# A change to a kernel

A Trainium2 kernel in Tile. Each change is traced through the code before it is run; then its result is given, and at the end why.

## The inputs

The reference program's inputs, by name, type and shape:

~~~text
L0_attn_a_x: float32 [4, 512, 128]
L0_attn_a_q_w: float32 [16, 64, 128]
L0_attn_a_q_b: float32 [16, 1, 64]
L0_attn_a_k_w: float32 [16, 64, 128]
L0_attn_a_k_b: float32 [16, 1, 64]
L0_attn_a_v_w: float32 [16, 64, 128]
L0_attn_a_v_b: float32 [16, 1, 64]
L0_attn_a_l_w: float32 [128, 1024]
L0_attn_a_l_b: float32 [1, 128]
L0_attn_b_w_attn: float32 [384, 128]
L0_attn_b_w_proj: float32 [128, 128]
L0_ffn_Wr: float32 [128, 16]
L0_ffn_Wg: float32 [16, 128, 64]
L0_ffn_Wu: float32 [16, 128, 64]
L0_ffn_Wd: float32 [16, 64, 128]
L0_ffn_Sg: float32 [128, 128]
L0_ffn_Su: float32 [128, 128]
L0_ffn_Sd: float32 [128, 128]
L1_attn_a_slope_rate: float32 [8, 1, 1]
L1_attn_a_qkvu_w: float32 [512, 128]
L1_attn_a_qkvu_b: float32 [512]
L1_attn_a_out_w: float32 [128, 128]
L1_attn_a_out_b: float32 [128]
L1_attn_a_theta: float32 [8, 1, 16]
L1_attn_b_w_norm_in: float32 [128]
L1_attn_b_w_norm_out: float32 [128]
L1_attn_b_router_w1: float32 [128, 64]
L1_attn_b_router_w2: float32 [64, 3]
L1_attn_b_router_b2: float32 [3]
L1_attn_b_ttt_w1: float32 [128, 32]
L1_attn_b_ttt_b1: float32 [32]
L1_attn_b_ttt_w2: float32 [32, 32]
L1_attn_b_ttt_b2: float32 [32]
L1_attn_b_lambdas: float32 [8]
L1_attn_b_slr_wq1: float32 [128, 32]
L1_attn_b_slr_wq2: float32 [128, 32]
L1_attn_b_slr_wk1: float32 [128, 32]
L1_attn_b_slr_wk2: float32 [128, 32]
L1_attn_b_slr_wv: float32 [128, 32]
L1_attn_b_slr_wo: float32 [32, 128]
L1_attn_b_slr_lam: float32 []
L1_attn_b_landmarks: float32 [64, 128]
L1_attn_b_mix_w: float32 [256, 128]
L1_attn_b_bus_compress: float32 [128, 128]
L1_attn_b_bus_expand: float32 [128, 128]
L1_attn_b_bus_publish: float32 [128, 128]
L1_ffn_W1: float32 [512, 128]
L1_ffn_b1: float32 [512]
L1_ffn_W2: float32 [128, 512]
L1_ffn_b2: float32 [128]
L2_attn_a_Wq: float32 [128, 128]
L2_attn_a_bq: float32 [128]
L2_attn_a_Wk: float32 [128, 128]
L2_attn_a_bk: float32 [128]
L2_attn_a_Wv: float32 [128, 128]
L2_attn_a_bv: float32 [128]
L2_attn_a_Wo: float32 [128, 128]
L2_attn_a_bo: float32 [128]
L2_attn_a_beta: float32 [1]
L2_attn_b_in_proj_w: float32 [512, 128]
L2_attn_b_conv_w: float32 [256, 4]
L2_attn_b_conv_b: float32 [256]
L2_attn_b_x_proj_w: float32 [96, 256]
L2_attn_b_dt_proj_w: float32 [256, 64]
L2_attn_b_dt_proj_b: float32 [256]
L2_attn_b_A_log: float32 [256, 16]
L2_attn_b_D: float32 [256]
L2_attn_b_out_proj_w: float32 [128, 256]
L2_ffn_gate_w: float32 [8, 128]
L2_ffn_gate_b: float32 [8]
L2_ffn_w1: float32 [8, 128, 176]
L2_ffn_b1: float32 [8, 176]
L2_ffn_w3: float32 [8, 128, 176]
L2_ffn_b3: float32 [8, 176]
L2_ffn_w2: float32 [8, 176, 128]
L2_ffn_b2: float32 [8, 128]
L2_ffn_sw1: float32 [128, 176]
L2_ffn_sb1: float32 [176]
L2_ffn_sw3: float32 [128, 176]
L2_ffn_sb3: float32 [176]
L2_ffn_sw2: float32 [176, 128]
L2_ffn_sb2: float32 [128]
L3_attn_a_qkv_w: float32 [128, 384]
L3_attn_a_qkv_b: float32 [384]
L3_attn_a_out_w: float32 [128, 128]
L3_attn_a_out_b: float32 [128]
L3_attn_b_in_proj_w: float32 [128, 512]
L3_attn_b_conv_w: float32 [256, 1, 4]
L3_attn_b_conv_b: float32 [256]
L3_attn_b_x_proj_w: float32 [256, 96]
L3_attn_b_dt_proj_w: float32 [64, 256]
L3_attn_b_dt_proj_b: float32 [256]
L3_attn_b_A_log: float32 [256, 16]
L3_attn_b_D_param: float32 [256]
L3_attn_b_out_proj_w: float32 [256, 128]
L3_ffn_wf: float32 [128, 128]
L3_ffn_uf: float32 [128, 128]
L3_ffn_bf: float32 [128]
L3_ffn_wi: float32 [128, 128]
L3_ffn_ui: float32 [128, 128]
L3_ffn_bi: float32 [128]
L3_ffn_wc: float32 [128, 128]
L3_ffn_uc: float32 [128, 128]
L3_ffn_bc: float32 [128]
L3_ffn_wo: float32 [128, 128]
L3_ffn_uo: float32 [128, 128]
L3_ffn_bo: float32 [128]
L3_ffn_in_c: float32 [128]
~~~

## The kernel

This version passes the check below. Parts that the changes do not touch are left out, as marked.

~~~python
from contextlib import ExitStack
import numpy as np
import concourse.bacc as bacc
import concourse.bass as bass
import concourse.tile as tile
from concourse import mybir
from concourse.bass_utils import run_bass_kernel_spmd
from concourse.masks import make_identity
F32 = mybir.dt.float32
AF = mybir.ActivationFunctionType
ALU = mybir.AluOpType
AX = mybir.AxisListType
PSUM = bass.MemoryType.PSUM
DRAM = bass.MemoryType.DRAM
P = 128
B, S, D = 4, 512, 128
NT = B * S
# ... lines 18 to 26 left out
        self.at = {}
# ... lines 28 to 35 left out
        self.at[name] = (group, off, a.shape)
# ... lines 37 to 91 left out
    for n, at in (("q", 0), ("k", 128)):
# ... lines 93 to 99 left out
    for n, at in (("q", 0), ("k", 128)):
# ... lines 101 to 208 left out
class Net:
    def __init__(self, ctx, tc, pk, dram):
# ... lines 211 to 219 left out
        self.xT = cp.tile([P, NT], F32, name="xT")
        self.final = self.ahead = False
        self.extra = ()
        x_in = dram["x"].rearrange("b (j p) d -> p (b j) d", p=P)
        for b in range(B):
            nc.sync.dma_start(self.x[:, CB * b : CB * b + CB], x_in[:, CB * b : CB * b + CB])
        self.w, self.dram = {}, dram
# ... lines 227 to 242 left out
        for n, v in (("1e-5", 1e-5), ("1e-6", 1e-6), ("f32", 1.1920929e-07)):
            self.eps[n] = cp.tile([P, 1], F32, name="eps" + n.replace("-", "_"))
            nc.gpsimd.memset(self.eps[n], v)
        self.primed = cp.tile([P, 1], F32, name="primed")
    def load(self, pool, *groups):
        for g in groups:
            a = self.dram["w_" + g]
            self.w[g] = pool.tile([P, a.shape[1]], F32, name="w_" + g)
            self.nc.sync.dma_start(self.w[g], a)
    def load_rows(self, pool, part):
        a = self.dram[part]
# ... lines 254 to 266 left out
    def mm(self, out, lhsT, rhs, start=True, stop=True, pin=False):
        i = self.nc.tensor.matmul(out, lhsT, rhs, start=start, stop=stop)
        if pin:
            self.tc.keep_in_program_order(i)
    def tr(self, out, in_, pin=True):
# ... lines 272 to 277 left out
    def transposed(self, pp, tag, outT, tok, pin=False):
        ps = pp.tile([P, CB, P], F32, tag=tag, name="ps_tr")
        for j in range(CB):
            self.tr(ps[:, j], tok[:, j], pin)
        i = self.nc.scalar.copy(outT, ps.rearrange("p j t -> p (j t)"))
# ... lines 283 to 301 left out
    def centred(self, b, keep=lambda i: i):
        for c in range(CB * b, CB * b + CB):
            i = self.nc.vector.tensor_scalar(
# ... lines 305 to 308 left out
                ALU.subtract,
# ... lines 310 to 334 left out
    def bias_x(self, b, bias):
        xb = self.x[:, CB * b : CB * b + CB]
        bb = self.row(bias).unsqueeze(1).to_broadcast([P, CB, D])
        self.nc.gpsimd.tensor_tensor(xb, xb, bb, ALU.add)
    def add_to_x(self, b, ps, keep=lambda i: i):
        xb = self.x[:, CB * b : CB * b + CB]
        keep(self.nc.vector.tensor_tensor(xb, xb, ps, ALU.add))
        self.moments(b, keep)
    def top2(self, sp, p, probs, n):
# ... lines 344 to 348 left out
        for _ in range(2):
# ... lines 350 to 360 left out
    def softmax_tok(self, sp, logits, n):
# ... lines 362 to 366 left out
        nc.vector.tensor_tensor(e, logits, m.unsqueeze(2).to_broadcast(shape), ALU.subtract)
# ... lines 368 to 373 left out
    def L0a(self):
# ... lines 375 to 380 left out
        ):
# ... lines 382 to 387 left out
            def query(m):
                b, pr = divmod(m, 8)
                ps = pp.tile([P, S], F32, tag="mm", name="ps_q")
# ... lines 391 to 393 left out
            def key(m):
                b, pr = divmod(m, 8)
                ps = pp.tile([P, S], F32, tag="mm", name="ps_k")
# ... lines 397 to 399 left out
            def value(b, c):
                if c == 0:
                    v[b] = rp.tile([P, CB, 1024], F32, tag="v", name="v", bufs=2)
                j, h = divmod(c, 2)
                hs = slice(h * 512, h * 512 + 512)
                at = b * S + j * P
                ps = pp.tile([P, S], F32, tag="mm", name="ps_v")
                self.mm(ps, xT[:, at : at + P], vw[:, hs], pin=True)
                nc.vector.tensor_tensor(v[b][:, j, hs], ps, vb[:, hs], ALU.add)
            def scores(n):
                m, j = divmod(n, CB)
# ... lines 411 to 427 left out
                if j == CB - 1:
                    b, pr = divmod(m, 8)
# ... lines 430 to 437 left out
            def sums(n):
                m, j = divmod(n, CB)
# ... lines 440 to 457 left out
                po = pp.tile([P, D], F32, tag="mm", name="ps_o")
# ... lines 459 to 492 left out
    def experts(
        self, pools, NH, last, weighed, n, wide, gates, hidden, w2, rest, bias=False
    ):
        nc, tc = self.nc, self.tc
        sp, rp, pp, dp = pools
# ... lines 498 to 504 left out
        dram = dp.tile([n, NT], F32, name="dram")
        hc, po, wt = {}, {}, {}
        plan = Plan()
        def turn(b):
            bs = slice(b * S, b * S + S)
            self.transposed(pp, "u", cwT[:, bs], cw[:, CB * b : CB * b + CB], pin=True)
            nc.sync.dma_start(dram[:, bs], cwT[off : off + n, bs])
        def fetch(b, k):
            f0, f1 = 4 * k * P, min(4 * k + 4, weighed) * P
            wt[b, k] = rp.tile([P, 4, S], F32, name="wt", bufs=2 if bias else 3)
            while f0 < f1:
                e, r = f0 // wide, f0 // P
                to = min((e + 1) * wide, (r + 1) * P)
                nc.sync.dma_start(
                    wt[b, k][f0 % P : f0 % P + to - f0, r - 4 * k],
                    dram[e : e + 1, b * S : b * S + S].to_broadcast([to - f0, S]),
# ... lines 521 to 534 left out
                po[b] = pp.tile([P, CB, D], F32, tag="mm", name="ps_o")
# ... lines 536 to 557 left out
        for b in range(B):
            at = max(NH * b - 9, 2)
            if b > 0:
                plan.at(at, gates, b, cw[:, CB * b : CB * b + CB, off : off + n])
# ... lines 562 to 566 left out
        gates(0, cw[:, :CB, off : off + n])
        for m in range(NH * B + 4):
            if m < NH * B:
                b, k = divmod(m, NH)
# ... lines 571 to 576 left out
    def L0f(self):
        nc, tc = self.nc, self.tc
        with (
# ... lines 580 to 582 left out
            tc.tile_pool(name="l0f_d", bufs=1, space=DRAM) as dp,
        ):
            xT, rest = self.norm(pp)
            wg, wu, wd = self.W("f0_Wg"), self.W("f0_Wu"), self.W("f0_Wd")
            def gates(b, cw):
# ... lines 588 to 594 left out
            def hidden(b, m, hc):
                xb, cs = xT[:, b * S : b * S + S], slice(m * P, m * P + P)
                pg = pp.tile([P, S], F32, tag="mm", name="ps_g")
                self.mm(pg, wg[:, cs], xb, pin=True)
                pu = pp.tile([P, S], F32, tag="u", name="ps_u")
                self.mm(pu, wu[:, cs], xb, pin=True)
                sg = rp.tile([P, S], F32, name="sg")
                nc.scalar.activation(sg, pg, AF.Silu)
                nc.vector.tensor_tensor(hc[:, m], sg, pu, ALU.mult)
            self.experts((sp, rp, pp, dp), 9, P, 8, 16, 64, gates, hidden, wd, rest)
    def L0b(self):
# ... lines 606 to 609 left out
        with ExitStack() as es:
# ... lines 611 to 616 left out
            def bank(name, shape=(P, S)):
                return pp.tile(list(shape), F32, tag="mm", name=name)
# ... lines 619 to 655 left out
            steps = [(b, g, j) for b in range(B) for g in range(4) for j in (3, 2, 1, 0)]
            imp, ez = {}, {}
            def weights(n):
                b, g, j = steps[n]
                w = (j + 1) * P
                sc = [bank("ps_s") for _ in range(4)]
# ... lines 662 to 695 left out
            def importance(n):
                b, g, j = steps[n]
# ... lines 698 to 710 left out
            def choose(half):
# ... lines 712 to 721 left out
                for _ in range((DROP + 7) // 8):
                    yield
# ... lines 724 to 757 left out
            for g in range(4):
                project_q(0, g, bank("ps_qk"))
                project_k(0, g, bank("ps_qk"))
                for h, f in enumerate((project_q, project_k)):
# ... lines 762 to 766 left out
            for n in range(64 + 3):
# ... lines 768 to 784 left out
                next(choice, None)
            for _ in choice:
                pass
            choice = choose(1)
            def into_q(n):
                b, g, _ = split(n)
# ... lines 791 to 798 left out
            def values(b):
# ... lines 800 to 803 left out
                nc.scalar.copy(
# ... lines 805 to 817 left out
            def gather(n):
# ... lines 819 to 830 left out
                if j == CB - 1:
                    ot = rp.tile([P, S], F32, tag="ot", name="ot", bufs=2)
                    keep(nc.scalar.copy(ot, po[g]))
                    ots[n] = ot
            def divide(n):
                b, g, _ = split(n)
# ... lines 837 to 857 left out
            def project(b):
                px = bank("ps_x", (P, CB, D))
                for j in range(CB):
                    self.mm(
                        px[:, j], oTs[b][:, j * P : j * P + P], self.W("b0_pw"), pin=True
                    )
                self.add_to_x(b, px)
# ... lines 865 to 867 left out
            for a in range(64):
# ... lines 869 to 882 left out
                if a % 16 == 15:
                    plan.at(m + 13, turn, a // 16)
                    plan.at(m + 18, project, a // 16)
            plan.at(4 * (4 - AHEAD) + 4, into_q, 3)
            for m in range(len(stream) + 20):
                plan.run(m)
                if m < len(stream):
                    f, n, i = stream[m]
                    f(n, i)
                    if f is largest and i == 3:
                        next(choice, None)
    def ahead_of_L1a(self):
# ... lines 895 to 913 left out
        def angles(g):
# ... lines 915 to 921 left out
            nc.vector.tensor_scalar(kf, kf, MAGIC, MAGIC, ALU.add, ALU.subtract)
# ... lines 923 to 961 left out
    def L1a(self):
        nc, tc = self.nc, self.tc
        with ExitStack() as es:
# ... lines 965 to 977 left out
            def features(b, n, g):
                ps = pp.tile([P, S], F32, tag="mm", name="ps_qk")
# ... lines 980 to 983 left out
                keep(nc.scalar.activation(t, ps, AF.Silu, bias=self.W(f"a1_{n}b")[:, g : g + 1]))
# ... lines 985 to 987 left out
                ps = pp.tile([P, CB, 8, 16], F32, tag="mm", name="ps_v")
# ... lines 989 to 999 left out
            def gate(b):
                u[b] = rp.tile([P, 2, S], F32, name="u")
                for g in range(2):
                    ps = pp.tile([P, S], F32, tag="mm", name="ps_u")
                    self.mm(
                        ps,
                        self.W("a1_uw")[:, g * P : g * P + P],
                        xT[:, b * S : b * S + S],
                        pin=True,
                    )
                    keep(
                        nc.scalar.activation(
                            u[b][:, g], ps, AF.Identity, bias=self.W("a1_ub")[:, g : g + 1]
                        )
                    )
            def keys(b):
                kt[b] = rp.tile([P, 2, CB, P], F32, name="kt", bufs=1)
                for g in range(2):
                    ps = pp.tile([P, CB, P], F32, tag="mm", name="ps_tb")
                    for j in range(CB):
                        self.tr(ps[:, j], qk["k", g, b][:, j * P : j * P + P])
                    keep(nc.scalar.copy(kt[b][:, g], ps))
            def products(b):
                ps_st[b] = pp.tile([P, 2, CB, 4, 16], F32, tag="mm", name="ps_st")
# ... lines 1024 to 1059 left out
            def within(b, g):
                sc = [pp.tile([P, 2, S], F32, tag="sc", name="ps_s") for _ in range(2)]
# ... lines 1062 to 1106 left out
            def output(b):
                pm = pp.tile([P, CB], F32, tag="mm", name="ps_m")
# ... lines 1109 to 1124 left out
                px = pp.tile([P, CB, D], F32, tag="mm", name="ps_x")
# ... lines 1126 to 1136 left out
                xb = self.x[:, CB * b : CB * b + CB]
                for j in range(CB):
                    nc.vector.scalar_tensor_tensor(
                        xb[:, j], px[:, j], rs[:, j : j + 1], xb[:, j], ALU.mult, ALU.add
# ... lines 1141 to 1143 left out
            self.prime(AF.Silu)
# ... lines 1145 to 1149 left out
            gate(0)
            turned(1)
            turned(2)
            for b in range(B):
# ... lines 1154 to 1163 left out
                if b == 0:
                    self.normed(B - 1, B)
                    self.prime(AF.Silu)
# ... lines 1167 to 1171 left out
                if b + 1 < B:
# ... lines 1173 to 1175 left out
                    gate(b + 1)
# ... lines 1177 to 1181 left out
                    self.ternary(f"w{b + 1}", pp.tile([P, 1], F32, tag="mm", name="ps_w"))
# ... lines 1183 to 1186 left out
    def ternary(self, n, ps):
        nc = self.nc
        w, t, h = self.W("f1_" + n), self.tern[:, :512], self.tern[:, 512:]
        nc.vector.tensor_reduce(h, w, AX.X, ALU.add, apply_absolute_value=True)
        self.mm(ps, self.ones, h, pin=True)
# ... lines 1192 to 1194 left out
        nc.vector.scalar_tensor_tensor(w, w, h, t, ALU.is_gt, ALU.subtract)
    def L1f(self):
        nc, tc = self.nc, self.tc
        w1, w2 = self.W("f1_w1"), self.W("f1_w2")
# ... lines 1199 to 1202 left out
        ):
            xT, rest = self.norm(pp, self.there)
            for b in range(B):
                self.bias_x(b, "f1_b2")
                h = rp.tile([P, 4, S], F32, name="h")
                for m in range(4):
                    ps = pp.tile([P, S], F32, tag="mm", name="ps_h")
                    self.mm(ps, w1[:, m * P : m * P + P], xT[:, b * S : b * S + S])
# ... lines 1211 to 1229 left out
        nc.vector.tensor_reduce(m, ps, AX.X, ALU.max, negate=True)
        nc.vector.tensor_scalar(m, m, scale, None, ALU.mult)
        nc.scalar.activation(out, ps, AF.Exp, bias=m, scale=scale, accum_out=z)
        nc.vector.reciprocal(z, z)
        nc.vector.tensor_scalar(out, out, z, None, ALU.mult)
    def L1b(self):
# ... lines 1236 to 1241 left out
        ):
            def bank(name, shape, tag="mm", bufs=2):
                return pp.tile(shape, F32, tag=tag, name=name, bufs=bufs)
# ... lines 1245 to 1256 left out
            def centred(out, b, k, eng):
                for c in range(CB * b, CB * b + CB):
                    i = eng.tensor_scalar(
# ... lines 1260 to 1263 left out
                        ALU.subtract,
# ... lines 1265 to 1285 left out
            q, k, v, ema, a, aT, cT, mixed, y, t = ({} for _ in range(10))
            def project(b):
                bs = slice(b * S, b * S + S)
                ps = bank("ps_q", [64, S])
                self.mm(ps, self.W("b1_q"), xT[:, bs], pin=True)
                q[b] = rp.tile([64, S], F32, name="q")
                nc.scalar.mul(q[b], ps, SC)
                ps = bank("ps_k", [64, S])
                self.mm(ps, self.W("b1_k"), xT[:, bs], pin=True)
                k[b] = rp.tile([64, S], F32, name="k")
                nc.vector.tensor_copy(k[b], ps)
# ... lines 1297 to 1309 left out
            def score(n):
                b, j = divmod(n, CB)
# ... lines 1312 to 1329 left out
                nc.vector.scalar_tensor_tensor(
                    a[n], ps[:, 0], z[:, 0:1], e, ALU.mult, ALU.subtract
                )
            def turn_scores(n):
                b, j = divmod(n, CB)
# ... lines 1335 to 1339 left out
                nc.scalar.copy(aT[b][:, :, j * P : j * P + P], ps)
            def context(b):
# ... lines 1342 to 1345 left out
                nc.scalar.copy(cT[b], ps)
# ... lines 1347 to 1357 left out
            def out(b):
# ... lines 1359 to 1369 left out
                nc.scalar.copy(y[b], ps)
# ... lines 1371 to 1373 left out
            def finish(b0):
                m2 = ms[:, CB * b0 : CB * b0 + 2 * CB]
                self.rsqrt(m2, m2, "f32", scale=1.0 / D)
                for b in (b0, b0 + 1):
# ... lines 1378 to 1399 left out
                    xb = self.x[:, CB * b : CB * b + CB]
                    nc.gpsimd.tensor_tensor(xb, xb, y[b], ALU.add)
# ... lines 1402 to 1455 left out
            for b in range(B):
                if b + 1 < B:
                    plan.at(CB * b + 2, project, b + 1)
# ... lines 1459 to 1467 left out
            project(0)
# ... lines 1469 to 1484 left out
            for b in range(B):
# ... lines 1486 to 1489 left out
                xb = self.x[:, CB * b : CB * b + CB]
                nc.vector.scalar_tensor_tensor(
                    xb, ps.unsqueeze(1).to_broadcast([P, CB, D]), 0.1, xb, ALU.mult, ALU.add
                )
                self.moments(b)
    def L2a(self):
# ... lines 1496 to 1501 left out
        ):
            def bank(name, tag, bufs=1, shape=(P, S)):
                return pp.tile(list(shape), F32, tag=tag, name=name, bufs=bufs)
            ident = self.ident
            wd = sp.tile([P, 2, P], F32, name="wd")
            be = sp.tile([P, 2], F32, name="be")
# ... lines 1508 to 1510 left out
            for m, n in enumerate("qk"):
                nc.gpsimd.tensor_tensor(
                    wd[:, m], self.W(f"a2_{n}ow"), self.W(f"a2_{n}w"), ALU.subtract
                )
                nc.vector.tensor_tensor(
                    bd[:, m, 0:1], self.W(f"a2_{n}ob"), self.W(f"a2_{n}b"), ALU.subtract
# ... lines 1517 to 1534 left out
            def project(b):
                xb = xT[:, b * S : b * S + S]
                for m, n in enumerate("qk"):
                    ps = bank("ps_d", "mm", 2)
                    self.mm(ps, wd[:, m], xb, pin=True)
                    for o in range(2):
                        t = rp.tile([P, S], F32, tag=f"{n}{o}", name="p" + n)
                        nc.scalar.activation(
                            t, ps, AF.Sigmoid, bias=bd[:, m, o : o + 1], scale=be[:, o : o + 1]
                        )
                        a[n, o, b] = t
                ps = bank("ps_v", "mm", 2)
                self.mm(ps, self.W("a2_vw"), xb, pin=True)
                a["v", b] = rp.tile([P, S], F32, name="v")
                nc.scalar.activation(a["v", b], ps, AF.Identity, bias=self.W("a2_vb"))
# ... lines 1550 to 1577 left out
            def divide(b):
# ... lines 1579 to 1584 left out
                nc.scalar.copy(r, ps[:, :, :H])
# ... lines 1586 to 1591 left out
            project(0)
            rest()
            past(0)
            project(1)
            for b in range(B):
# ... lines 1597 to 1600 left out
                if b + 2 < B:
                    project(b + 2)
                divide(b)
                output(b)
    def L2f(self):
        nc, tc = self.nc, self.tc
        NH = 13
        with (
# ... lines 1609 to 1611 left out
            tc.tile_pool(name="l2f_d", bufs=1, space=DRAM) as dp,
        ):
            xT, rest = self.norm(pp)
            w1, w3, w2 = self.W("f2_w1"), self.W("f2_w3"), self.W("f2_w2")
            b1, b3 = self.W("f2_b1"), self.W("f2_b3")
            def gates(b, cw):
# ... lines 1618 to 1627 left out
            def hidden(b, m, hc):
                n = P if m < NH - 1 else 48
                xb, cs = xT[:, b * S : b * S + S], slice(m * P, m * P + n)
                p1 = pp.tile([P, S], F32, tag="mm", name="ps_1")
                self.mm(p1[:n], w1[:, cs], xb, pin=True)
                p3 = pp.tile([P, S], F32, tag="u", name="ps_3")
                self.mm(p3[:n], w3[:, cs], xb, pin=True)
# ... lines 1635 to 1639 left out
                nc.scalar.activation(hc[:n, m], t[:n], AF.Silu)
            f = self.follow
            if f:
                def bank(name):
                    return pp.tile([P, S], F32, tag="u", name=name)
                self.extra = tuple(
                    (at, f[n], *a, bank)
                    for at, n, *a in (
# ... lines 1648 to 1656 left out
                        (32, "br"),
                        (33, "exps"),
                        (34, "cr"),
# ... lines 1660 to 1662 left out
                        (40, "gate", 0),
                        (41, "gate", 1),
# ... lines 1665 to 1670 left out
            self.experts(
                (sp, rp, pp, dp), NH, 48, 11, 8, 176, gates, hidden, w2, rest, bias=True
            )
    def mamba_ahead(self, g, spare):
# ... lines 1675 to 1677 left out
        dp = self.m0.enter_context(tc.tile_pool(name=g + "_d0", bufs=1, space=DRAM))
        w = {n: self.W(f"{g}_{n}") for n in ("in", "cb", "xp", "dw", "db", "al", "d", "ow")}
        m = self.m = {"w": w, "sets": {}}
        ident, xT = self.ident, self.xT
# ... lines 1682 to 1689 left out
        dram = m["dram"] = {0: dp.tile([P, 2, S], F32, name="dram0")}
        u, sz, dl, du, br, cr = m["sets"][0]
        xd = sz[:64, 0]
        if spare:
            e, ln = (
                self.xn[:, n : n + 8].rearrange("p (c j) d -> p c (j d)", c=2) for n in (0, 8)
            )
            wl = sz
        else:
            m["sets"][1] = self.mamba_set(sp, 1)
            e0, w0, l0, e1 = (m["sets"][1][i][:, c] for i in range(2) for c in range(2))
            e, wl, ln = (e0, e1), (w0, sz[:, 0]), (l0, sz[:, 1])
# ... lines 1702 to 1734 left out
        def conv(c, bank):
            ps = bank("ps_x")
            self.mamba_conv(ps, wc, 0, c)
            keep(nc.scalar.activation(u[:, c], ps, AF.Silu, bias=w["cb"][:, c : c + 1]))
        def gate(c, bank):
            ps = bank("ps_z")
            self.mm(ps, w["in"][:, 256 + c * P : 256 + c * P + P], xT[:, :S], pin=True)
            keep(nc.scalar.activation(sz[:, c], ps, AF.Silu))
        def project(out, at, n, copy, bank):
            ps = bank("ps_d")
            for c in range(2):
                self.mm(
                    ps[:n],
                    w["xp"][:, c * 320 + at : c * 320 + at + n],
                    u[:, c],
                    start=c == 0,
                    stop=c == 1,
                    pin=True,
                )
            keep(copy(out, ps[:n]))
        def step(c, bank):
# ... lines 1756 to 1758 left out
            keep(nc.vector.tensor_scalar(dl[:, c], ps, db, 0.0, ALU.add, ALU.max))
# ... lines 1760 to 1764 left out
        def exps(bank):
            keep(nc.scalar.activation(e, e, AF.Exp, scale=-1.0))
            self.prime(AF.Silu)
        def log(e, wl, ln, by_act=False):
# ... lines 1769 to 1772 left out
            keep(nc.scalar.activation(ln, e, AF.Ln, bias=ones[:, 0:1]))
            keep(nc.vector.scalar_tensor_tensor(wl, wl, 1.0, e, ALU.subtract, ALU.subtract))
        def logs(bank):
            log(e, wl, ln)
            self.prime(AF.Silu)
        def rest(c, bank):
            l, v = half(ln, c), half(wl, c)
            for o, x, y, op in (
                (l, l, v, ALU.subtract),
                (dl[:, c], dl[:, c], l, ALU.add),
                (du[:, c], dl[:, c], u[:, c], ALU.mult),
            ):
                keep((nc.gpsimd if c else nc.vector).tensor_tensor(o, x, y, op))
            nc.sync.dma_start(dram[0][:, c], dl[:, c])
        copy = nc.vector.tensor_copy
        return {
            "rates": rates,
            "constants": constants,
            "norm": norm,
            "turn": turn,
            "conv": conv,
            "gate": gate,
            "xd": lambda bank: project(xd, 0, 64, copy, bank),
            "br": lambda bank: project(br, 64, P, copy, bank),
            "cr": lambda bank: project(cr, 192, P, copy, bank),
            "step": step,
            "exps": exps,
            "logs": logs,
            "log": lambda c, bank: log(e[c], wl[c], ln[c], by_act=c == 1),
            "rest": rest,
        }
    def mamba_set(self, sp, k):
        return [
            sp.tile([P, 2, S] if n in ("u", "sz", "dl", "du") else [P, S], F32, name=f"{n}{k}")
            for n in ("u", "sz", "dl", "du", "br", "cr")
        ]
    def mamba_turn(self, b, bank):
        ps = bank("ps_tr").rearrange("p (j t) -> p j t", j=CB)
        for j in range(CB):
            self.tr(ps[:, j], self.xn[:, CB * b + j])
        i = self.nc.scalar.copy(
            self.xT[:, b * S : b * S + S], ps.rearrange("p j t -> p (j t)")
        )
        self.tc.keep_in_program_order(i)
    def mamba_conv(self, ps, wc, b, c, taps=(3, 2, 1, 0)):
        for i in taps:
            self.mm(
                ps[:, 3 - i :],
                wc[:, i, c * P : c * P + P],
                self.xT[:, b * S : b * S + S - 3 + i],
                start=i == 3,
                stop=i == 0,
                pin=True,
            )
    def mamba(self, g):
        nc, tc = self.nc, self.tc
        LAG, SPREAD, AHEAD, FETCH = 4, 2, 3, 5
        with ExitStack() as es:
            sp = es.enter_context(tc.tile_pool(name=g + "_s", bufs=1))
            rp = es.enter_context(tc.tile_pool(name=g + "_r", bufs=2))
            pp = es.enter_context(tc.tile_pool(name=g + "_p", bufs=1, space=PSUM))
            dp = es.enter_context(tc.tile_pool(name=g + "_d", bufs=2, space=DRAM))
            keep = tc.keep_in_program_order
            m0 = self.m
            w, am, wc, dram = m0["w"], m0["am"], m0["wc"], m0["dram"]
            spread, gather, skip, ones = (m0[n] for n in ("spread", "gather", "skip", "ones"))
            xT = self.xT
            sets = m0["sets"]
            if 1 not in sets:
                sets[1] = self.mamba_set(sp, 1)
            def bank(name):
                return pp.tile([P, S], F32, tag="mm", name=name)
            def prepare(b):
                u, sz, dl, du, br, cr = sets[b % 2]
                xb = b * S
                raw = rp.tile([P, 2, S], F32, tag="t", name="raw")
                for c in range(2):
                    ps = bank("ps_x")
                    self.mamba_conv(ps, wc, b, c, (3, 2))
                    yield
                    self.mamba_conv(ps, wc, b, c, (1, 0))
                    nc.scalar.activation(
# ... lines 1855 to 1878 stand in the diff
                    ps = bank("ps_d")
                    for c in range(2):
                        self.mm(
                            ps[:n],
                            w["xp"][:, c * 320 + at : c * 320 + at + n],
                            u[:, c],
                            start=c == 0,
                            stop=c == 1,
                            pin=True,
                        )
# ... lines 1889 to 1894 stand in the diff
                    self.xn[:, n : n + 8].rearrange("p (c j) d -> p c (j d)", c=2) for n in (0, 8)
                )
                for c in range(2):
                    db = w["db"][:, c : c + 1]
                    ps = bank("ps_dt")
                    self.mm(ps, w["dw"][:, c * P : c * P + P], xd, pin=True)
                    nc.scalar.activation(dl[:, c], ps, AF.Relu, bias=db)
                    nc.scalar.activation(e[:, c], ps, AF.Abs, bias=db)
                nc.scalar.activation(e, e, AF.Exp, scale=-1.0)
# ... lines 1904 to 1925 stand in the diff
            ring = [sp.tile([P, 2, S], F32, name=f"da{n}") for n in range(6)]
            for t in ring:
                nc.gpsimd.memset(t[:, 1, 0:1], 0.0)
            da = {n: ring[n % 6] for n in range(16 * B)}
            def place(n):
                b, k = divmod(n, 16)
                c, k = divmod(k, 8)
                i, h = divmod(k, 2)
                return b, c, i, h
            def fetch(n):
                b, c, i, h = place(n)
                for t in range(2):
                    m = 4 * (2 * t + h) + i
                    nc.sync.dma_start(
                        da[n][:, t, t:],
                        dram[b][8 * m : 8 * m + 8, c, t:].unsqueeze(0).to_broadcast([16, 8, S - t]),
                    )
            def decay(n):
                b, c, i, h = place(n)
                for t in range(2):
                    at = 16 * c + 4 * (2 * t + h) + i
                    src = da[n][:, t]
                    if n < SPREAD:
                        r = slice(64 * t, 64 * t + 64)
                        src = pp.tile([P, S], F32, tag="y", name="ps_dl") if t else bank("ps_dl")
                        self.mm(src, spread[r, 4 * h + i], sets[0][2][r, c], pin=True)
                    keep(
                        nc.scalar.activation(
                            da[n][:, t, t:], src[:, t:], AF.Exp, scale=am[:, at : at + 1]
                        )
                    )
            def gain(n):
                b, c, i, h = place(n)
                dx[n] = pp.tile([P, 2, S], F32, tag="du", name="ps_du", bufs=3)
                for t in range(2):
                    r = slice(64 * t, 64 * t + 64)
                    self.mm(dx[n][:, t], spread[r, 4 * h + i], sets[b % 2][3][r, c], pin=True)
            def product(n):
                br = sets[n // 16 % 2][4].unsqueeze(1).to_broadcast([P, 2, S])
                keep(nc.vector.tensor_tensor(dx[n], dx[n], br, ALU.mult))
            def scan(n):
                hc[n] = rp.tile([P, 2, S], F32, name="hc", bufs=7)
                h, a, x = (t.rearrange("p t s -> p (t s)") for t in (hc[n], da[n], dx[n]))
                keep(nc.vector.tensor_tensor_scan(h, a, x, 0.0, ALU.mult, ALU.add))
                cr = sets[n // 16 % 2][5].unsqueeze(1).to_broadcast([P, 2, S])
                if n == 16 * B - 1:
                    keep(nc.vector.tensor_tensor(hc[n], hc[n], cr, ALU.mult))
                else:
                    nc.gpsimd.tensor_tensor(hc[n], hc[n], cr, ALU.mult)
            def read(n):
                b, c, i, _ = place(n)
                if n % 8 == 0:
                    yp[c] = pp.tile([P, S], F32, tag="y", name="ps_y")
                    self.mm(yp[c], skip[:, c], sets[b % 2][0][:, c], stop=False, pin=True)
                    if c == 0:
                        y[b] = rp.tile([P, 2, S], F32, name="y")
                for h in range(2):
                    for t in range(2):
                        r = 32 * (2 * t + h)
                        self.mm(
                            yp[c][r : r + 32],
                            gather[:, i],
                            hc[n + h][:, t],
                            start=False,
                            stop=i == 3,
                            pin=True,
                        )
            def gated(b, c):
                keep(nc.vector.tensor_tensor(y[b][:, c], yp[c], sets[b % 2][1][:, c], ALU.mult))
            def output(b):
                ps = bank("ps_o").rearrange("p (j d) -> p j d", j=CB)
                for j in range(CB):
                    for c in range(2):
                        self.mm(
                            ps[:, j],
                            y[b][:, c, j * P : j * P + P],
                            w["ow"][:, c * D : c * D + D],
                            start=c == 0,
                            stop=c == 1,
                            pin=True,
                        )
                self.add_to_x(b, ps, keep)
            if g == "L2b":
                self.roots(B - 1, B, keep)
            self.prime(AF.Exp)
            gain(0)
            decay(0)
            gain(1)
            product(0)
            if g == "L2b":
                self.centred(B - 1, keep)
            decay(1)
            for n in range(SPREAD, FETCH):
                fetch(n)
            decay(2)
# ... lines 2021 to 2026 stand in the diff
                if n + 1 < 16 * B:
                    product(n + 1)
                if n < 16 * B:
                    scan(n)
                if n + 2 < 16 * B:
# ... lines 2032 to 2041 stand in the diff
                    read(m)
                    if m % 8 == 6:
                        last = m == 16 * B - 2
                        plan.at(n if last else n + 1, gated, m // 16, m // 8 % 2)
                        if m % 16 == 14:
                            plan.at(n if last else n + 4, output, m // 16)
                plan.run(n)
        self.m0.close()
    def L2b(self):
        self.mamba("L2b")
    def L3a(self):
        nc, tc = self.nc, self.tc
        H = S // 2
        with ExitStack() as es:
            sp = es.enter_context(tc.tile_pool(name="l3a_s", bufs=1))
            pp = es.enter_context(tc.tile_pool(name="l3a_p", bufs=2, space=PSUM))
            keep = tc.keep_in_program_order
            tri = sp.tile([P, P], F32, name="tri3")
            nc.gpsimd.memset(tri, 1.0)
            nc.gpsimd.affine_select(
                out=tri,
                in_=tri,
                compare_op=ALU.is_ge,
                fill=0.0,
                base=0,
                pattern=[[1, P]],
                channel_multiplier=-1,
            )
            tri8 = tri.unsqueeze(1).to_broadcast([P, 8, P])
            ident = self.ident
            head = sp.tile([P, 64], F32, name="head")
            nc.gpsimd.memset(head, 0.0)
            nc.vector.tensor_reduce(
                head[:, :16], ident.rearrange("p (g e) -> p g e", e=8), AX.X, ALU.add
            )
            same = sp.tile([P, 16, 8], F32, name="same")
            nc.vector.tensor_copy(same, head[:, :16].unsqueeze(2).to_broadcast([P, 16, 8]))
            same = same.rearrange("p g e -> p (g e)")
            ith = sp.tile([P, 4], F32, name="ith")
            nc.vector.tensor_reduce(
                ith, head[:, :16].rearrange("p (r i) -> p i r", i=4), AX.X, ALU.add
            )
            back = sp.tile([P, 16, 8], F32, name="back")
            for t in range(2):
                nc.vector.tensor_copy(
                    back[64 * t : 64 * t + 64],
                    ident[64 * t : 64 * t + 64, 64 * t : 64 * t + 16]
                    .unsqueeze(2)
                    .to_broadcast([64, 16, 8]),
                )
            back = back.rearrange("p h e -> p (h e)")
            rp = es.enter_context(tc.tile_pool(name="l3a_r", bufs=2))
            vm = [
                [sp.tile([P, CB, 4, 4, 8], F32, name=f"vm{n}{i}") for i in range(4)]
                for n in range(2)
            ]
            for t in vm[0] + vm[1]:
                nc.gpsimd.memset(t, 0.0)
            xT = self.xT
            vb = self.row("a3_vb").unsqueeze(1).to_broadcast([P, CB, D])
            bias = self.W("a3_b")
            one = self.ones[:, 0:1].to_broadcast([P, S])
            f, ex, v, km, em, wt, kc, r, rz, pv, po, ps = ({} for _ in range(12))
            def bank(name, shape, tag="mm", bufs=2):
                return pp.tile(list(shape), F32, tag=tag, name=name, bufs=bufs)
            def turned(b):
                self.transposed(
                    pp, "mm", xT[:, b * S : b * S + S], self.xn[:, CB * b : CB * b + CB], pin=True
                )
            def feature(b, n):
                p = bank("ps_f", (P, S))
                self.mm(p, self.W("a3_w")[:, n * P : n * P + P], xT[:, b * S : b * S + S], pin=True)
                f[b, n] = rp.tile([P, S], F32, tag=f"f{n}", name="f", bufs=3 - n)
                ex[n] = rp.tile([P, S], F32, name="ex")
                bn = bias[:, n : n + 1]
                keep(nc.scalar.activation(ex[n], p, AF.Exp, bias=bn))
                keep(nc.scalar.activation(f[b, n], p, AF.Relu, bias=bn))
            def elu(b, n):
                keep(
                    nc.vector.scalar_tensor_tensor(
# ... lines 2122 to 2140 left out
            def turn_keys(b):
# ... lines 2142 to 2145 left out
                keep(nc.scalar.copy(wt["k", b], p))
# ... lines 2147 to 2169 left out
            def scores(b, i):
                sc = [bank("ps_s", (P, 2, CB, P), "sc") for _ in range(2)]
# ... lines 2172 to 2179 left out
            def masked(b, i):
                for t in (1, 0):
# ... lines 2182 to 2184 left out
                    if i > 0 and t == 1:
                        keep(nc.scalar.copy(e8, s8))
# ... lines 2187 to 2221 left out
            def divide(b):
                r[b] = rp.tile([P, S], F32, name="r")
                for t in range(2):
# ... lines 2225 to 2227 left out
                    keep(nc.scalar.copy(r[b][:, t * H : t * H + H], p[:, :H]))
# ... lines 2229 to 2309 left out
    def L3f(self):
# ... lines 2311 to 2316 left out
        ):
            xT, f = self.xT, self.follow
            bo = self.W("f3_bo")
            ps, gates, po, h = {}, {}, {}, {}
            def bank(name):
                return pp.tile([P, S], F32, tag="mm", name=name)
# ... lines 2323 to 2330 left out
            def states(b):
                for n in "icf":
                    self.mm(ps[n, b], self.W("f3_u" + n), c, start=False, pin=True)
                    t = gates[n] = rp.tile([P, S], F32, tag="g" + n, name="gate")
                    fn = AF.Tanh if n == "c" else AF.Sigmoid
                    keep(nc.scalar.activation(t, ps[n, b], fn, bias=self.W("f3_b" + n)))
                    if n == "c":
                        keep(nc.vector.tensor_tensor(t, t, gates["i"], ALU.mult))
                keep(nc.vector.tensor_tensor(gates["f"], gates["f"], c, ALU.mult))
                keep(nc.vector.tensor_tensor(c, gates["f"], gates["c"], ALU.add))
# ... lines 2341 to 2394 left out
            if f:
                self.prime(AF.Silu)
# ... lines 2397 to 2405 left out
                f["br"](bank)
                f["rest"](0, bank)
                self.prime(AF.Exp)
                f["cr"](bank)
                self.centred(3, keep)
                f["turn"](1, bank)
                self.late = (
# ... lines 2413 to 2417 left out
                    (5, f["gate"], 0),
                    (6, f["gate"], 1),
# ... lines 2420 to 2426 left out
def kernel(**inputs):
# ... lines 2428 to 2430 left out
    dram = {
# ... lines 2432 to 2435 left out
    with tile.TileContext(nc) as tc, ExitStack() as ctx:
        net = Net(ctx, tc, pk, dram)
        for b in range(B):
            net.moments(b)
        for i, s in enumerate(STAGES):
# ... lines 2441 to 2467 left out
~~~

## The check

Each version is built for the chip and then run in the instruction-level simulator with its race detector on. The run must end, and the outputs must be finite and agree with the reference within bounds. A version can fail by a data race, a semaphore race, a deadlock, NaN or inf, wrong values, a read of memory that it has not written, or a refusal by the build. The simulator fills memory that was never written with NaN and refuses most reads of bytes that still belong to an earlier tile. Tile gives a tile its slot at its first write; tiles of one tag take their slots in the order in which the code first writes them, while other ready work may be reordered; a deadlock over slots is found when the kernel is built. The race detector takes semaphore waits and drains, with what follows from them, as order. Queue order serves between TensorE's matmuls and transposes, except in the row-tile case below; on another engine it does not order a compute instruction's write after an earlier compute instruction's read, whatever the distance. It also counts as data races, when nothing orders them, two engines on one PSUM bank and 32-partition quadrant, reads included; two matmuls from different row tiles of one tiling mode into one bank and quadrant; and two Pool instructions in which different Q7 cores both read or both write the same 16 partitions, the cores being counted from each operand's start partition. A wait on an engine's compute instruction covers its earlier compute instructions. Most reads of SBUF or PSUM bytes last written under another tensor's name are refused, padding included.

## Change 1, to the kernel above

~~~diff
--- before.py
+++ after.py
@@ -1855,24 +1855,18 @@
                         raw[:, c], ps, AF.Identity, bias=w["cb"][:, c : c + 1]
                     )
                     yield
-                def gate():
-                    raw = rp.tile([P, 2, S], F32, tag="t", name="raw")
-                    for c in range(2):
-                        ps = bank("ps_z")
-                        self.mm(
-                            ps,
-                            w["in"][:, 256 + c * P : 256 + c * P + P],
-                            xT[:, xb : xb + S],
-                            pin=True,
-                        )
-                        nc.scalar.copy(raw[:, c], ps)
-                        if c == 0:
-                            yield
-                    nc.scalar.activation(sz, raw, AF.Silu)
-                    yield
+                z = rp.tile([P, 2, S], F32, tag="t", name="z")
+                def gate(c):
+                    ps = bank("ps_z")
+                    self.mm(
+                        ps,
+                        w["in"][:, 256 + c * P : 256 + c * P + P],
+                        xT[:, xb : xb + S],
+                        pin=True,
+                    )
+                    nc.scalar.copy(z[:, c], ps)
                 nc.scalar.activation(u, raw, AF.Silu)
-                gates = gate()
-                next(gates)
+                gate(0)
                 yield
                 xd = rp.tile([64, S], F32, name="xd", bufs=1)
                 def project(out, at, n):
@@ -1889,6 +1883,8 @@
                     nc.scalar.copy(out, ps[:n])
                 project(xd, 0, 64)
                 yield
+                project(br, 64, P)
+                yield
                 dram[b] = dp.tile([P, 2, S], F32, name="dram")
                 e = rp.tile([P, 2, S], F32, tag="t", name="e")
                 w1, ln = (
@@ -1904,22 +1900,26 @@
                 nc.scalar.activation(w1, e, AF.Identity, bias=ones[:, 0:1])
                 nc.scalar.activation(ln, w1, AF.Ln)
                 nc.scalar.activation(w1, w1, AF.Identity, bias=ones[:, 1:2])
+                yield
+                steps = (
+                    (w1, w1, e, ALU.subtract),
+                    (ln, ln, w1, ALU.subtract),
+                    (dl, dl, ln, ALU.add),
+                )
                 for c in range(2):
-                    for o, x, y, op in (
-                        (w1, w1, e, ALU.subtract),
-                        (ln, ln, w1, ALU.subtract),
-                        (dl, dl, ln, ALU.add),
-                        (du, dl, u, ALU.mult),
-                    ):
+                    for k, (o, x, y, op) in enumerate(steps):
                         nc.gpsimd.tensor_tensor(o[:, c], x[:, c], y[:, c], op)
-                    nc.sync.dma_start(dram[b][:, c], dl[:, c])
-                yield
-                yield
-                project(br, 64, P)
-                yield
-                project(cr, 192, P)
-                yield
-                for _ in gates:
+                        if k == 2:
+                            nc.sync.dma_start(dram[b][:, c], dl[:, c])
+                        if (c, k) == (0, 1):
+                            project(cr, 192, P)
+                        if (c, k) == (0, 2):
+                            gate(1)
+                        if (c, k) == (1, 0):
+                            nc.scalar.activation(sz, z, AF.Silu)
+                        yield
+                for c in range(2):
+                    nc.gpsimd.tensor_tensor(du[:, c], dl[:, c], u[:, c], ALU.mult)
                     yield
             plan = Plan()
             dx, hc, yp, y = {}, {}, {}, {}
@@ -2021,6 +2021,7 @@
             for at, f, *a in self.late:
                 plan.at(at, f, *a, bank)
             ahead = prepare(1)
+            pace = {0: 2, 1: 0, 2: 2, 4: 2, 6: 2, 8: 2}
             for n in range(16 * B + 10):
                 if n + FETCH < 16 * B:
                     fetch(n + FETCH)
@@ -2032,10 +2033,10 @@
                     gain(n + 2)
                 if n + AHEAD < 16 * B:
                     decay(n + AHEAD)
-                b, k = divmod(n + 2, 16)
+                b, k = divmod(n + 4, 16)
                 if k == 0 and 1 < b + 1 < B:
                     ahead = prepare(b + 1)
-                if n >= 1:
+                for _ in range(pace.get(n, 1)):
                     next(ahead, None)
                 m = n - 1 - LAG
                 if n % 2 == 1 and 0 <= m < 16 * B:
~~~

### Trace

**1. The diff by hunk.**
- Hunk 1: the generator `gate()` becomes a function `gate(c)`. Tile `z` (rp, tag "t", 2 slots) replaces the inner `raw`. `gate(0)` stays beside the `u` activation.
- Hunk 2: `project(br, 64, P)` moves ahead of `dram[b]` and `e`.
- Hunk 3: the Pool chain is cut into six one-op steps. `project(cr)`, `gate(1)` and the `sz` activation sit among them, and `du` comes last.
- Hunks 4 and 5: a `pace` dictionary; `prepare(b+1)` starts at `divmod(n + 4, 16)` instead of `n + 2`, and the `n >= 1` guard goes.

**2. Yields in the new `prepare`.** The conv loop gives Y1 to Y4. Y5 is `u` and `gate(0)`, Y6 `xd`, Y7 `br`. Y8 is `dl`, `e`, `w1`, `ln`. Y9 is (0,0); Y10 is (0,1) with `cr`; Y11 is (0,2) with the c=0 DMA and `gate(1)`. Y12 is (1,0) with `sz`, Y13 is (1,1), Y14 is (1,2) with the c=1 DMA. Y15 and Y16 are the two halves of `du`. That makes sixteen.

**3. Is each generator finished before `ahead` is rebound?** For prepare(1), n=0..11 gives 2,0,2,1,2,1,2,1,2,1,1,1 = 16. At n=12, `divmod(16,16)` is (1,0), so prepare(2) starts and runs one step a trip over n=12..27. At n=28, (2,0) starts prepare(3), which runs over 28..43. At n=44, b+1=4 is refused by `1 < b + 1 < B`. All three finish exactly, and no `du` half is dropped.

**4. Are new values ready in program order?** For b=1, `fetch(16)` is called at n=11 and needs `dram[1][:, 0]`, written at Y11 (n=7). `fetch(24)` at n=19 needs c=1, from Y14 (n=9). `gain(16)` at n=14 reads `du`, complete at n=11. `product(16)` at n=15 reads `br` from n=4, and `scan(16)` reads `cr` from Y10 (n=6).
For b=2, the c=0 DMA is at n=22 and `fetch(32)` at n=27; `du` is complete at n=27 and `gain(32)` runs at n=30. For b=3, everything moves by 16: DMA at 38 against fetch at 43, `du` at 43 against gain at 46.

**5. Does the earlier start overwrite a set still in use?** prepare(2) writes set 0.
- `u`: written at n=16. Its last skip matmul is m=8, at n=13.
- `br`: written at n=18; `product(15)` ran at n=14.
- `dl`: written at n=19; the set-0 decay matmuls precede the loop.
- `cr`: written at n=21; `scan(15)` ran at n=15.
- `sz`: written at Y12, n=23. `gated(0,1)` comes from m=14 at n=19, planned for n+1=20. Three trips remain.
- `du`: written at n=26 and 27; `gain(15)` was at n=13.

prepare(3) on set 1 writes `sz` at n=39, with `gated(1,1)` at 36, and `u` at n=32, with the m=24 skip at 29. Tile sees these accesses and adds the waits, since the recorded order is right.

**6. Tag "t" with two slots.** First writes go `raw`, `z`, `e`, the same order as before. `e` takes `raw`'s slot once the `u` activation has read it. `z` is held until Y12, and `e` is last read at (1,0), also Y12. The next `raw` is written at the next Y2, later in program order. No slot waits on a later instruction. `z[:, 0]` and `z[:, 1]` are written at Y5 and Y11, before the whole-tile read, so nothing unwritten is read.

**7. PSUM tag "mm", one slot.** The pool has `bufs=1`; three `du` tiles take six banks, "y" one, "mm" one, eight in all. A conv tile stays open over one yield, between taps (3, 2) and (1, 0). Could another `bank()` fall inside, behind pinned matmuls? For prepare(1), both halves now run in one trip: Y1,Y2 at n=0 and Y3,Y4 at n=2. For prepare(2), the openings are 12 to 13 and 14 to 15, where the visible plan holds only `gated(0,0)` at 12, without a bank. For prepare(3), they are 28 to 29 and 30 to 31; `gated(1,0)` is at 28. `output` runs at 23, 39, 55 and 67, outside every opening. The visible late gates are at 5 and 6. Nothing closes a slot cycle.

**8. Scratch in `xn`.** `w1` and `ln` cover all sixteen blocks of `self.xn`. prepare(1) now writes them at n=5; before, its seventh step did so at n=7. `mamba_turn` reads `xn`, so a late turn planned for n=5 or 6 would now read scratch, since `plan.run(n)` follows `ahead`. The printed late entries at 5 and 6 are gates, which read `xT[:, :S]`. The entries before them are left out, as is L2b's list.

**9. Start at n=0.** prepare(1) reads `xT[:, S:2S]` before `plan.run(0)`. In L3f, `f["turn"](1, bank)` runs before `self.late` is formed, so that stage is closed. For L2b, the place of turn 1 is left out and no printed line contradicts an earlier one.

**10. Scratch inside set 1.** In the non-spare mode, the early work borrows `u1` and `sz1`. prepare(1) now writes `u1` at n=3 and `sz1` at n=8. `rest(1)` reads `wl[1]` and `ln[1]`, both in set 0's `sz`. `log(1)` uses `e1` in `sz1`. Its result must reach `dram[0][:, 1]` before `fetch(8)` at n=3, well before n=8. `u1[:, 1]` serves `rest(0)`, already called in L3f.

**11. Operands.** The Pool ops take [P, 512] slices of SBUF tiles, all from partition 0, so each Q7 core keeps its own 16 partitions. The Trainium skill's PSUM page bars GpSimd from PSUM; the PSUM reads here are ScalarE copies. In the DRAM pool, `dram[3]` is first written at n=38, and `dram[1]` is last fetched at n=26. Each `dl` half is DMAed after its own (c,2) op, which Tile tracks.

**12. Weighing.** The step count matches the schedule exactly, and every printed overwrite follows its last read. The riskiest new access is the `sz` activation of prepare(2) at n=23, closed by `plan.at(n if last else n + 1, gated, ...)`, which puts the last read at n=20. What remains open is an unseen late turn against steps 8 and 9, which would give wrong values. The forecast is a pass.

Verdict before the run: it passes the check (chance of passing: 80 in 100).

### Result

The version passed the check.

## Why change 1 passed

A near version deadlocked:

~~~text
DeadlockException: Deadlock detected!
Tile ps_tr_11625 (needed by I-11626, InstMatmult from kernel.py::272) is waiting for a slot of tag 'mm' of pool 'L2b_p' (bufs=1); all of that tag's slots are held by ps_x_11622.
If the tiles on a line above must be live at the same time, raise bufs= for their tag or give some of them another tag.
  line 2436, in kernel: with tile.TileContext(nc) as tc, ExitStack() as ctx:
~~~

From that version to this one:

~~~diff
--- before.py
+++ after.py
@@ -2022,4 +2022,5 @@
                 plan.at(at, f, *a, bank)
             ahead = prepare(1)
+            pace = {0: 2, 1: 0, 2: 2, 4: 2, 6: 2, 8: 2}
             for n in range(16 * B + 10):
                 if n + FETCH < 16 * B:
@@ -2036,5 +2037,5 @@
                 if k == 0 and 1 < b + 1 < B:
                     ahead = prepare(b + 1)
-                for _ in range(0 if n == 0 else 2 if n in (2, 4, 5, 6) else 1):
+                for _ in range(pace.get(n, 1)):
                     next(ahead, None)
                 m = n - 1 - LAG
~~~

The place most easily broken is the one-slot "mm" tag of `L2b_p`. A conv tile `ps_x` stays open across the yield between `self.mamba_conv(ps, wc, b, c, (3, 2))` and `(1, 0)`. All these matmuls are pinned, so any `bank()` call issued in between needs a slot that only a later matmul and its activation can release.

The near version advanced 0, 1, 2 and 1 steps at n=0 to 3. It opened the c=0 tile at n=1 and the c=1 tile at n=2, each across that trip's `plan.run(n)`. The message shows `ps_tr_11625` waiting while `ps_x_11622` holds the only slot. The kernel before the change also held a conv tile open over `plan.run(1)` and passed, but its openings were at n=1 and n=3. With the planned list untouched, the turn therefore likely sits at n=2; the list is not printed.

`pace = {0: 2, 1: 0, 2: 2, ...}` runs both halves of c=0 at n=0 and both of c=1 at n=2, so prepare(1) holds no conv tile open at any `plan.run`. The rule comes from the message and the code: with `bufs=1`, no other "mm" tile may be issued between a tile's opening and its release in pinned order.

The near loop also gives prepare(1) only 15 steps by n=11, leaving the c=1 half of `du` undone; not run.

On a chip. No chip run of this version is shown, and a pass in the simulator leaves that open.

The trace in hindsight. The forecast was right. Step 7 decided it: it asked whether a `bank()` falls inside a conv opening and found "Y1,Y2 at n=0 and Y3,Y4 at n=2". Step 3's total of 16 steps by n=11 holds as well. Steps 7, 8 and 9 rested partly on left-out planned entries and on L2b's left-out setup. The pass settles for the simulator the doubts of steps 8 and 9: no late turn reads scratch in `xn`, and the xT block of batch 1 is ready at n=0. The near run shows that a planned turn really does compete for "mm" early in L2b, which step 7 had not located.

To carry over. When a generator that yields between a PSUM tile's first and last pinned matmuls is repaced, list for each trip which tile is open when other planned work runs, and check that none of it needs the same one-slot tag. Count also that the steps reach the generator's end before it is replaced.
